# A change to a kernel

A Trainium2 kernel in raw Bass. Each change is traced through the code before it is run; then its result is given, and at the end why.

## The inputs

From the reference program:

~~~python
kernel_name = 'mk_seq_postln_d1_jaxref_r4_d7de12'
~~~

The reference program's inputs, by name, type and shape:

~~~text
L0_attn_x: float32 [1, 2048, 1024]
L0_attn_Wqkv: float32 [1024, 768]
L0_attn_bqkv: float32 [768]
L0_attn_Wo: float32 [256, 1024]
L0_attn_bo: float32 [1024]
L0_ffn_gate_qweight: int32 [128, 2752]
L0_ffn_gate_scales: float32 [8, 2752]
L0_ffn_gate_qzeros: int32 [8, 344]
L0_ffn_gate_g_idx: int32 [1024]
L0_ffn_up_qweight: int32 [128, 2752]
L0_ffn_up_scales: float32 [8, 2752]
L0_ffn_up_qzeros: int32 [8, 344]
L0_ffn_up_g_idx: int32 [1024]
L0_ffn_down_qweight: int32 [344, 1024]
L0_ffn_down_scales: float32 [21, 1024]
L0_ffn_down_qzeros: int32 [21, 128]
L0_ffn_down_g_idx: int32 [2752]
~~~

## The kernel

This version passes the check below. Parts that the changes do not touch are left out, as marked.

~~~python
import numpy as np
import concourse.bass as bass
from concourse import mybir
from concourse.alu_op_type import AluOpType as ALU
ACT = mybir.ActivationFunctionType
F32 = mybir.dt.float32
F32R = mybir.dt.float32r
BF16 = mybir.dt.bfloat16
I32 = mybir.dt.int32
AX_X = mybir.AxisListType.X
P = 128
BANK = 512
TOKENS, HID, HEAD, INTER = 2048, 1024, 256, 2752
PACK, BITS = 8, 4
# ... lines 15 to 17 left out
TT = CHUNK // P
KT = HID // P
HT = HEAD // P
NKEY = TOKENS // P
KB = TOKENS // BANK
NH = HID // BANK
HALF = TOKENS // 2
HALVES = TOKENS // HALF
HC = HALF // BANK
HTT = HALF // P
PAIR = 2 * P
PAIRS = -(-INTER // PAIR)
INTER_PAD = PAIRS * PAIR
GROUPS_IN = HID // 128
GROUPS_DOWN = INTER // 128
BLOCKS = PAIRS + 1
ROW_IN = PAIR + PAIR // 2
ROW_DOWN = HID + HID // 2
QUAD = 4
UNIT = QUAD * PAIR
assert UNIT == HID and QUAD * ROW_IN == ROW_DOWN
SBUF_FIRST = 16512
class Map:
    def __init__(self, nc, at):
        self.nc, self.at = nc, at
    def put(self, name, shape, dtype):
        t = self.nc.alloc_sbuf_tensor_at(name, shape, dtype, offset=self.at)
        self.at += -(-int(np.prod(shape[1:])) * (2 if dtype == BF16 else 4) // 32) * 32
        assert self.at <= self.nc.sbuf_usable_end, (name, self.at)
        return t
class Steps:
    def __init__(self, eng, sem, value):
        self.eng, self.sem, self.value = eng, sem, value
    def mark(self, ins):
        ins.then_inc(self.sem, 1)
        self.value = self.value + 1
    def wait(self):
        self.eng.wait_ge(self.sem, self.value)
# ... lines 56 to 63 left out
def phase_qkv(nc, d, ps, keep, sem):
# ... lines 65 to 86 left out
    tab_in, tab_out, z_done = sem("a_tab_in"), sem("a_tab_out"), sem("a_z_done")
# ... lines 88 to 92 left out
    whi_done, wlo_done = sem("a_whi_done"), sem("a_wlo_done")
    xhi_done, xlo_done = sem("a_xhi_done"), sem("a_xlo_done")
# ... lines 95 to 104 left out
    def unpack_zeros(dve, step):
        for n, (name, groups) in enumerate((("gate", GROUPS_IN), ("up", GROUPS_IN), ("down", GROUPS_DOWN))):
            words = zp[name].shape[1]
            if n:
                dve.wait_ge(z_done, n)
            for j in range(PACK):
                ins = dve.tensor_scalar(znib[0:groups, 0:words, j], zp[name][0:groups, :], BITS * j, 15,
                                        ALU.logical_shift_right, ALU.bitwise_and)
            step.mark(ins)
            step.wait()
            dve.tensor_scalar(zbf[name][0:groups, :], znib[0:groups, 0:words, :].rearrange("g w j -> g (w j)"),
                              1.0, None, ALU.add).then_inc(z_done, 1)
    def form_rows(dve, step):
        for name, groups, stride in (("gate", GROUPS_IN, BLOCKS), ("up", GROUPS_IN, BLOCKS), ("down", GROUPS_DOWN, 1)):
            g, out = g_idx[name], keep["row_" + name]
            a, b = gi_a[:, 0:g.shape[1]], gi_b[:, 0:g.shape[1]]
            for make in (lambda: dve.tensor_copy(a, g[:, :]),
                         lambda: dve.tensor_scalar(b, a, 0.0, float(groups), ALU.is_lt, ALU.mult),
                         lambda: dve.tensor_tensor(b, a, b, ALU.add),
                         lambda: dve.tensor_scalar(a, b, 0.0, float(groups - 1), ALU.max, ALU.min),
                         lambda: dve.tensor_scalar(out, a, float(stride), None, ALU.mult)):
                step.mark(make())
                step.wait()
    with nc.Block() as block:
# ... lines 129 to 148 left out
        def _(pool):
            for name, groups in (("gate", GROUPS_IN), ("up", GROUPS_IN), ("down", GROUPS_DOWN)):
                pool.dma_start(zp[name][0:groups, :], d["zeros_" + name]).then_inc(tab_in, 16)
                pool.dma_start(g_idx[name][:, :], d["g_idx_" + name]).then_inc(tab_in, 16)
            for name in ("gate", "up"):
                tab = d["table_" + name].rearrange("(g b) w -> g b w", b=BLOCKS)
                src = d["scales_" + name].rearrange("g (b n) -> g b n", n=PAIR)
                pool.dma_start(tab[:, 0:PAIRS, 0:PAIR], src).then_inc(tab_out, 16)
                pool.dma_start(tab[:, PAIRS:BLOCKS, 0:PAIR], src[:, 0:1, :]).then_inc(tab_out, 16)
            pool.dma_start(d["table_down"][:, 0:HID], d["scales_down"]).then_inc(tab_out, 16)
# ... lines 159 to 163 left out
            for n, name in enumerate(("gate", "up")):
                pool.wait_ge(z_done, n + 1)
                tab = d["table_" + name].rearrange("(g b) w -> g b w", b=BLOCKS)
                src = zbf[name][0:GROUPS_IN, :].bitcast(F32).rearrange("g (b n) -> g b n", n=PAIR // 2)
                pool.dma_start(tab[:, 0:PAIRS, PAIR:ROW_IN], src).then_inc(tab_out, 16)
                pool.dma_start(tab[:, PAIRS:BLOCKS, PAIR:ROW_IN], src[:, 0:1, :]).then_inc(tab_out, 16)
# ... lines 170 to 174 left out
        def _(act):
            for k in range(KT):
                act.wait_ge(w_in[k], 16)
                act.activation(w_hi[:, k, :], w_f32[:, k, :], ACT.Copy).then_inc(whi_done, 1)
# ... lines 179 to 181 left out
            def chunk(c, fetch):
                for f in range(4):
# ... lines 184 to 189 left out
                    act.activation(out, ps[:, f, :], ACT.Identity, bias=bias_col[:, f:f + 1]).then_inc(qkhi_done, 1)
                if fetch:
                    for k in range(KT):
                        act.wait_ge(x_in[k], 16 * c + 32)
                        if k < KT - 1:
                            act.wait_ge(x_used, (KT - 1) * c + k + 1)
# ... lines 196 to 207 left out
        def _(dve):
            dve.sem_inc(qklo_done, 4)
            dve.sem_inc(v_done, TT)
            for k in range(KT):
                dve.wait_ge(whi_done, k + 1)
                dve.tensor_tensor(w_lo[:, k, :], w_f32[:, k, :], w_hi[:, k, :].bitcast(F32), ALU.subtract
                                  ).then_inc(wlo_done, 1)
# ... lines 215 to 220 stand in the diff
                    dve.wait_ge(qkhi_done, 4 * c + f + 1)
                    if f < HT:
                        hi, lo = q_hl[:, 0, f, :], q_hl[:, 1, f, :]
                    else:
                        hi, lo = (t[:, f - HT, bass.ts(c, CHUNK)] for t in (k_hi, k_lo))
                    dve.scalar_tensor_tensor(out=lo, in0=ps[:, f, :], scalar=bias_col[:, f:f + 1], in1=hi.bitcast(F32),
                                             op0=ALU.add, op1=ALU.subtract).then_inc(qklo_done, 1)
                if fetch:
                    for k in range(KT):
                        dve.wait_ge(xhi_done, KT * (c + 1) + k + 1)
                        dve.tensor_tensor(x_lo[:, k, :], x_f32[:, k, :], x_hi[:, k, :].bitcast(F32), ALU.subtract
                                          ).then_inc(xlo_done, 1)
                for t in range(TT):
                    dve.wait_ge(v_ready, TT * c + t + 1)
                    dve.wait_ge(vlo_done, TT * c + t + 1)
                    dve.tensor_tensor(v_f32[:, t, :], ps[:, 4 + t, 0:HEAD], bias_v[:, :], ALU.add).then_inc(v_done, 1)
                for t in range(TT):
                    dve.wait_ge(vhi_done, TT * c + t + 1)
                    tile = bass.ds(c * TT + t, 1)
                    dve.tensor_tensor(v_lo[:, tile, :].rearrange("p a h -> p (a h)"), v_f32[:, t, :],
                                      v_hi[:, tile, :].rearrange("p a h -> p (a h)").bitcast(F32), ALU.subtract
                                      ).then_inc(vlo_done, 1)
            dve.sem_inc(vlo_done, TT)
# ... lines 244 to 253 stand in the diff
                for k in range(KT):
                    pe.wait_ge(wlo_done, k + 1)
                    pe.wait_ge(xlo_done, KT * c + k + 1)
                    for f in range(4):
# ... lines 258 to 264 left out
                for k in range(KT):
                    for t in range(TT):
# ... lines 267 to 271 left out
                        if k == KT - 1 and t < TT - 1:
                            mm.then_inc(v_ready, 1)
                    mm.then_inc(x_used if k < KT - 1 else v_ready, 1)
def layer_norm_steps(dve, keep, x, stats, mv, step, var_done):
    for h in range(NH):
        ins = dve.bn_stats(stats[:, h, :], x[:, h * BANK:(h + 1) * BANK])
# ... lines 278 to 289 stand in the diff
    o_hi, o_lo = m.put("b_o_hi", [P, HT, CHUNK], F32R), m.put("b_o_lo", [P, HT, CHUNK], F32R)
    x = m.put("b_x", [P, TT, HID], F32)
    neg_max, neg_bias = m.put("b_neg_max", [P, TT], F32), m.put("b_neg_bias", [P, TT], F32)
# ... lines 293 to 298 stand in the diff
    x_in = [sem(f"b_x_in{t}") for t in range(TT)]
    x1_out = [sem(f"b_x1_out{t}") for t in range(TT)]
    wohi_done, wolo_done = sem("b_wohi_done"), sem("b_wolo_done")
    scores_ready = sem("b_scores_ready")
# ... lines 303 to 307 left out
    bo_added, var_done, rstd_done, x1_done = (sem(n) for n in ("b_bo_added", "b_var_done", "b_rstd_done", "b_x1_done"))
    step_sem, eps_sem = sem("b_step"), sem("b_eps_step")
    x_tiles = d["x"].rearrange("(n p) h -> n p h", p=P)
    x1_tiles = d["x1_scratch"].rearrange("(n p) h -> n p h", p=P)
    with nc.Block() as block:
        @block.sync
        def _(sp):
            sp.dma_start(wo_f32[:, :, :], d["Wo"].rearrange("(h p) n -> p h n", p=P)).then_inc(wo_in, 16)
# ... lines 316 to 321 stand in the diff
                    sp.dma_start(x[:, t, :], x_tiles[c * TT + t]).then_inc(x_in[t], 16)
# ... lines 323 to 332 stand in the diff
                    pool.wait_ge(x_in[t], 16 * c + 16)
                    pool.tensor_tensor(out=x[:, t, :], in0=x[:, t, :], in1=bo[:, :], op=ALU.add).then_inc(bo_added, 1)
                for t in range(TT):
                    wait_apart(pool, keep, var_done, TT * c + t + 1)
                    pool.tensor_scalar(var_eps[:, t:t + 1], mv[:, t, 1:2], EPS, None, ALU.add).then_inc(eps_sem, 1)
                    pool.wait_ge(eps_sem, TT * c + t + 1)
                    pool.tensor_tensor(out=rstd[:, t:t + 1], in0=var_eps[:, t:t + 1], in1=keep["minus_half"][:, 0:1],
                                       op=ALU.pow).then_inc(rstd_done, 1)
        @block.scalar
        def _(act):
            act.wait_ge(wo_in, 32)
            for h in range(HT):
                act.activation(wo_hi[:, h, :], wo_f32[:, h, :], ACT.Copy).then_inc(wohi_done, 1)
            with act.Fori(0, CHUNKS) as c:
                act.wait_ge(scores_ready, TT * c + TT)
                act.dma_start(q_hl[:, :, :, :].rearrange("p s h t -> p (s h t)").bitcast(F32), d["q_scratch"][c]
                              ).then_inc(q_in, 16)
# ... lines 350 to 355 left out
                for k in range(NKEY):
# ... lines 357 to 359 left out
                    act.activation(pt_hi[:, k % RING, :], ps[:, k % 2, :], ACT.Copy).then_inc(pthi_done, 1)
                for h in range(HT):
                    act.wait_ge(o_ready, c + 1)
                    act.activation(o_hi[:, h, :], ps[:, 2 + h, :], ACT.Copy).then_inc(ohi_done, 1)
        @block.vector
        def _(dve):
# ... lines 366 to 370 left out
            STEPS = 2 * TT + 1
            with dve.Fori(0, CHUNKS) as c:
                step = Steps(dve, step_sem, STEPS * c)
                for t in range(TT):
# ... lines 375 to 378 left out
                    step.wait()
                    dve.tensor_scalar(neg_bias[:, t:t + 1], neg_max[:, t:t + 1], scale, None, ALU.mult
                                      ).then_inc(bias_ready, 1)
                for k in range(NKEY):
                    dve.wait_ge(pthi_done, NKEY * c + k + 1)
                    dve.tensor_tensor(pt_lo[:, k % RING, :], ps[:, k % 2, :], pt_hi[:, k % RING, :].bitcast(F32),
                                      ALU.subtract).then_inc(ptlo_done, 1)
                for h in range(HT):
                    dve.wait_ge(ohi_done, HT * c + h + 1)
# ... lines 388 to 390 left out
                step.wait()
                def normalise(t):
                    dve.wait_ge(rstd_done, TT * c + t + 1)
                    dve.tensor_scalar(x[:, t, :], x[:, t, :], mv[:, t, 0:1], rstd[:, t:t + 1], ALU.subtract, ALU.mult
                                      ).then_inc(x1_done, 1)
                for t in range(TT):
                    dve.wait_ge(proj_ready, TT * c + t + 1)
                    dve.wait_ge(bo_added, TT * c + t + 1)
                    bank = 4 + NH * (t % 2)
                    dve.scalar_tensor_tensor(out=x[:, t, :], in0=ps[:, bank:bank + NH, :].rearrange("p b n -> p (b n)"),
                                             scalar=row_inv[:, t:t + 1], in1=x[:, t, :], op0=ALU.mult, op1=ALU.add
                                             ).then_inc(proj_added, 1)
                    dve.wait_ge(proj_added, TT * c + TT + t + 1)
                    layer_norm_steps(dve, keep, x[:, t, :], stats, mv[:, t, :], step, var_done)
# ... lines 405 to 410 stand in the diff
            pe.wait_ge(keep["const"], 3)
            with pe.Fori(0, CHUNKS) as c:
                pe.wait_ge(q_in, 16 * c + 16)
                for t in range(TT):
# ... lines 415 to 424 left out
                def turn(k):
                    if k == 0:
                        pe.wait_ge(exp_done, TT * c + TT)
                    if k >= 2:
                        pe.wait_ge(ptlo_done, NKEY * c + k - 1)
                    for t in range(TT):
                        tr = pe.transpose(ps[:, k % 2, t * P:(t + 1) * P], prob[:, t, k * P:(k + 1) * P],
                                          keep["ident"][:, :])
                    tr.then_inc(pt_ready, 1)
# ... lines 434 to 444 left out
                pe.wait_ge(wolo_done, HT)
                pe.wait_ge(olo_done, HT * c + HT)
                for t in range(TT):
                    if t >= 2:
                        pe.wait_ge(proj_added, TT * c + TT + t - 1)
                    for n in range(NH):
                        for h in range(HT):
                            lhs = [o[:, h, t * P:(t + 1) * P] for o in (o_hi, o_lo)]
                            rhs = [w[:, h, n * BANK:(n + 1) * BANK] for w in (wo_hi, wo_lo)]
                            mm = three_pass(pe, ps[:, 4 + NH * (t % 2) + n, :], lhs, rhs, h == 0, h == HT - 1)
# ... lines 455 to 488 stand in the diff
    silu_done, h_made, hhi_done, hlo_done = sem("c_silu_done"), sem("c_h_made"), sem("c_hhi_done"), sem("c_hlo_done")
    acc_done = sem("c_acc_done")
    var_done, rstd_done, x2_done = sem("c_var_done"), sem("c_rstd_done"), sem("c_x2_done")
# ... lines 492 to 504 stand in the diff
                body(h, p, p + h * PAIRS, False)
            body(h, PAIRS - 1, h * PAIRS + PAIRS - 1, True)
            yield h
    def more(h, last):
        return not (last and h == HALVES - 1)
# ... lines 510 to 547 stand in the diff
                for t in range(HTT):
                    sp.wait_ge(x2_done, HTT * h + t + 1)
                    sp.dma_start(out_tiles[h, t], acc[:, t, :]).then_inc(out_done[t], 16)
                for t in range(HTT):
                    sp.wait_ge(out_done[t], 16 * (h + 1))
                    if h < HALVES - 1:
# ... lines 554 to 598 stand in the diff
                    pool.wait_ge(eps_step, HTT * h + t + 1)
                    pool.tensor_tensor(out=rstd[:, t:t + 1], in0=var_eps[:, t:t + 1], in1=keep["minus_half"][:, 0:1],
                                       op=ALU.pow).then_inc(rstd_done, 1)
        @block.scalar
        def _(act):
            def in_hi_unit(n, w, half):
                out = in_hi[:, w, QUAD * half:QUAD * (half + 1), :].rearrange("p i n -> p (i n)")
                act.wait_ge(w_made, n + 1)
                act.activation(out, wt[:, half, :], ACT.Copy).then_inc(whi_done, 1)
            def x_hi_quad(h, k, bank):
                act.wait_ge(xt_ready, XT * h + k + 1)
                t, quad = k // 2, k % 2
                act.activation(x_hi[:, QUAD * quad:QUAD * (quad + 1), t * P:(t + 1) * P],
                               ps[:, bank, :].rearrange("p (i t) -> p i t", t=P), ACT.Copy).then_inc(xhi_done, 1)
            def body(h, p, g, last):
                for b in range(BLK):
# ... lines 615 to 617 left out
                    act.activation(silu[:, b, :], ps[:, b, :], ACT.Silu).then_inc(silu_done, 1)
                    if b < 2:
                        act.wait_ge(w_made, unit(g, DN0 + b) + 1)
                        act.wait_ge(down_ready, g * DN + DN)
                        act.activation(dn_hi[:, b, :], wt[:, b, :], ACT.Copy).then_inc(whi_done, 1)
# ... lines 623 to 626 left out
                if more(h, last):
                    act.wait_ge(gate_ready, g * BLK + BLK)
                    in_hi_unit(unit(g, GA), 0, 0)
                h_high(0)
                if more(h, last):
                    in_hi_unit(unit(g, GB), 0, 1)
                for b in range(1, BLK):
                    h_high(b)
# ... lines 635 to 691 stand in the diff
            def in_low(n, w, half):
                hi, lo = (t[:, w, QUAD * half:QUAD * (half + 1), :].rearrange("p i n -> p (i n)") for t in (in_hi, in_lo))
                w_low(n, half, hi, lo)
            def x_low_quad(h, k, bank):
                dve.wait_ge(xhi_done, XT * h + k + 1)
                t, quad = k // 2, k % 2
# ... lines 698 to 703 stand in the diff
                    dve.wait_ge(up_ready, g * BLK + b + 1)
                    dve.wait_ge(silu_done, g * BLK + b + 1)
                    if b >= 2:
                        dve.wait_ge(hlo_done, g * BLK + b - 1)
                    dve.tensor_tensor(h_f32[:, b % 2, :], silu[:, b, :], ps[:, 4 + b, :], ALU.mult).then_inc(h_made, 1)
                def h_low(b):
                    dve.wait_ge(hhi_done, g * BLK + b + 1)
                    hi, lo = (t[:, b // HC, (b % HC) * BANK:(b % HC + 1) * BANK] for t in (h_hi, h_lo))
                    dve.tensor_tensor(lo, h_f32[:, b % 2, :], hi.bitcast(F32), ALU.subtract).then_inc(hlo_done, 1)
                def add(n):
                    t, b = n // NH, n % NH
                    part = acc[:, t, b * BANK:(b + 1) * BANK]
                    dve.wait_ge(down_ready, g * DN + DN + n + 1)
                    if b == 0:
                        dve.wait_ge(acc_in[t], 16 * (h + 1))
                    bank = (4 * t + b) % 8 if turned else n % 8
                    dve.tensor_tensor(part, ps[:, bank, :], part, ALU.add).then_inc(acc_done, 1)
                def add_tile(t):
                    for n in range(NH * t, NH * t + NH):
                        add(n)
                    if turned:
# ... lines 725 to 740 stand in the diff
                    in_low(unit(g, GB), 0, 1)
                h_low(1)
                h_make(2)
                h_low(2)
# ... lines 745 to 791 stand in the diff
                t, quad = k // 2, k % 2
                if quad == 0:
                    pe.wait_ge(ring_in[t % 2], 16 * (HTT // 2 * h + t // 2 + 1))
                cols = x_ring[:, t % 2, :].rearrange("p (r i) -> p i r", i=PACK)
                for i in range(QUAD):
                    tr = pe.transpose(ps[:, bank, i * P:(i + 1) * P], cols[:, QUAD * quad + i, :], keep["ident"][:, :])
                tr.then_inc(xt_ready, 1)
            def body(h, p, g, last):
                turned = last and h < HALVES - 1
                for w, ready in ((0, gate_ready), (1, up_ready)):
                    for j in range(2):
                        for c in range(HC):
# ... lines 804 to 809 stand in the diff
                                mm = three_pass(pe, ps[:, 4 * w + b, :], (in_hi[:, w, i, cols], in_lo[:, w, i, cols]),
                                                (x_hi[:, i, toks], x_lo[:, i, toks]), i == 0, i == KT - 1)
                            mm.then_inc(ready, 1)
                pe.wait_ge(wlo_done, unit(g, DN1) + 1)
                for t in range(HTT):
                    if t % TT == 0:
                        pe.wait_ge(hlo_done, g * BLK + HC + t // TT + 1)
                    for b in range(NH):
# ... lines 818 to 823 left out
                        else:
                            pe.wait_ge(acc_done, g * DN + DN + (n - 4 if turned else n - 8) + 1)
# ... lines 826 to 830 left out
                    if turned:
                        for k in (2 * t, 2 * t + 1):
                            if t == 0:
                                pe.wait_ge(silu_done, g * BLK + x_bank(k) + 1)
                            elif t == 1:
                                pe.wait_ge(h_made, g * BLK + BLK + x_bank(k) - 4 + 1)
                            else:
                                pe.wait_ge(xlo_done, XT * (h + 1) + k - 4 + 1)
                            turn(h + 1, k, x_bank(k))
# ... lines 840 to 852 stand in the diff
    d["out"] = out
    sems = {}
    def sem(name):
        sems[name] = nc.alloc_semaphore(name)
        return sems[name]
    d["q_scratch"] = nc.dram_tensor("q_scratch", (CHUNKS, P, 2 * HT * CHUNK), F32).ap()
    d["x1_scratch"] = nc.dram_tensor("x1_scratch", (TOKENS, HID), F32).ap()
    d["table_gate"] = nc.dram_tensor("table_gate", (GROUPS_IN * BLOCKS, ROW_IN), F32).ap()
    d["table_up"] = nc.dram_tensor("table_up", (GROUPS_IN * BLOCKS, ROW_IN), F32).ap()
    d["table_down"] = nc.dram_tensor("table_down", (GROUPS_DOWN, ROW_DOWN), F32).ap()
    m = Map(nc, SBUF_FIRST)
    ident, minus_half = m.put("ident", [P, P], F32), m.put("minus_half", [P, 1], F32)
    keep = {"ident": ident, "minus_half": minus_half, "const": sem("const")}
    for name, n in (("gate", KT), ("up", KT), ("down", 2 * PAIRS)):
        keep["row_" + name] = m.put("row_" + name, [P, n], I32)[:, :]
    keep["end_const"] = m.at
    for name in ("k_hi", "k_lo"):
        keep[name] = m.put(name, [P, HT, TOKENS], F32R)
    for name in ("v_hi", "v_lo"):
        keep[name] = m.put(name, [P, NKEY, HEAD], F32R)
# ... lines 873 to 880 stand in the diff
    out = out.transpose(1, 0, 2)
    return np.ascontiguousarray(np.concatenate([out, out[:wrap]]))
def _wide(a, n, axis):
    shape = list(a.shape)
    shape[axis] = n
# ... lines 886 to 888 left out
def kernel(**inputs):
# ... lines 890 to 893 left out
    q_down = _wide(a["ffn_down_qweight"], (PAIRS + 1) * PAIR // PACK, 0)
    q_down[PAIRS * PAIR // PACK:] = q_down[:PAIR // PACK]
    arrays = {
# ... lines 897 to 915 left out
        "shift": np.tile(np.arange(0, 32, BITS, dtype=np.int32), P // PACK).reshape(P, 1),
# ... lines 917 to 924 left out
~~~

## The check

Each version is built for the chip and then run in the instruction-level simulator with its race detector on. The run must end, and the outputs must be finite and agree with the reference within bounds. A version can fail by a data race, a semaphore race, a deadlock, NaN or inf, wrong values, a read of memory that it has not written, or a refusal by the build. The simulator fills memory that was never written with NaN and refuses most reads of bytes that still belong to an earlier tile. The race detector takes semaphore waits and drains, with what follows from them, as order. Queue order serves between TensorE's matmuls and transposes, except in the row-tile case below; on another engine it does not order a compute instruction's write after an earlier compute instruction's read, whatever the distance. It also counts as data races, when nothing orders them, two engines on one PSUM bank and 32-partition quadrant, reads included; two matmuls from different row tiles of one tiling mode into one bank and quadrant; and two Pool instructions in which different Q7 cores both read or both write the same 16 partitions, the cores being counted from each operand's start partition. A wait on an engine's compute instruction covers its earlier compute instructions. Most reads of SBUF or PSUM bytes last written under another tensor's name are refused, padding included.

## Change 1, to the kernel above

~~~diff
--- before.py
+++ after.py
@@ -215,6 +215,10 @@
                 dve.wait_ge(xhi_done, k + 1)
                 dve.tensor_tensor(x_lo[:, k, :], x_f32[:, k, :], x_hi[:, k, :].bitcast(F32), ALU.subtract
                                   ).then_inc(xlo_done, 1)
+            dve.wait_ge(tab_in, 16 * 6)
+            step = Steps(dve, sem("a_step"), 0)
+            unpack_zeros(dve, step)
+            form_rows(dve, step)
             dve.wait_ge(bias_in, 32)
             def chunk(c, fetch):
                 for f in range(4):
@@ -244,10 +248,6 @@
             with dve.Fori(0, CHUNKS - 1) as c:
                 chunk(c, True)
             chunk(CHUNKS - 1, False)
-            dve.wait_ge(tab_in, 16 * 6)
-            step = Steps(dve, sem("a_step"), 0)
-            unpack_zeros(dve, step)
-            form_rows(dve, step)
         @block.tensor
         def _(pe):
             with pe.Fori(0, CHUNKS) as c:
@@ -278,12 +278,12 @@
     step.mark(ins)
     wait_apart(dve, keep, step.sem, step.value)
     dve.bn_aggr(mv, stats[:, :, :].rearrange("p h s -> p (h s)")).then_inc(var_done, 1)
-def phase_attention(nc, d, ps, keep, sem):
+def phase_attention(nc, d, ps, keep, sem, feed):
     m = Map(nc, keep["end"])
-    wo_f32 = m.put("b_wo_f32", [P, HT, HID], F32)
     wo_hi, wo_lo = m.put("b_wo_hi", [P, HT, HID], F32R), m.put("b_wo_lo", [P, HT, HID], F32R)
     bo = m.put("b_bo", [P, HID], F32)
     q_hl = m.put("b_q_hl", [P, 2, HT, CHUNK], F32R)
+    wo_f32 = Map(nc, m.at).put("b_wo_f32", [P, HT, HID], F32)
     prob = m.put("b_prob", [P, TT, TOKENS], F32)
     RING = 4
     pt_hi, pt_lo = m.put("b_pt_hi", [P, RING, CHUNK], F32R), m.put("b_pt_lo", [P, RING, CHUNK], F32R)
@@ -293,6 +293,7 @@
     row_sum, row_inv = m.put("b_row_sum", [P, TT], F32), m.put("b_row_inv", [P, TT], F32)
     stats = m.put("b_stats", [P, NH, 6], F32)
     mv, var_eps, rstd = m.put("b_mv", [P, TT, 2], F32), m.put("b_var_eps", [P, TT], F32), m.put("b_rstd", [P, TT], F32)
+    assert m.at <= feed.start
     k_hi, k_lo, v_hi, v_lo = keep["k_hi"], keep["k_lo"], keep["v_hi"], keep["v_lo"]
     scale = float(HEAD) ** -0.5
     wo_in, q_in = sem("b_wo_in"), sem("b_q_in")
@@ -316,6 +317,11 @@
             sp.dma_start(bo[:, :], d["bo"].to_broadcast([P, HID])).then_inc(wo_in, 16)
             for t in range(TT):
                 sp.sem_inc(x1_out[t], 16)
+            sp.dma_start(feed.shift[:, :], d["shift"]).then_inc(feed.shift_in, 16)
+            for w in range(2):
+                feed.load_in(sp, w, 0)
+            for t in range(2):
+                feed.load_dn(sp, t, 0)
             with sp.Fori(0, CHUNKS) as c:
                 for t in range(TT):
                     sp.wait_ge(x1_out[t], 16 * c + 16)
@@ -323,10 +329,17 @@
                 for t in range(TT):
                     sp.wait_ge(x1_done, TT * c + t + 1)
                     sp.dma_start(x1_tiles[c * TT + t], x[:, t, :]).then_inc(x1_out[t], 16)
+            for t in range(2):
+                feed.load_ring(sp, 0, t)
             for t in range(TT):
                 sp.wait_ge(x1_out[t], 16 * (CHUNKS + 1))
         @block.gpsimd
         def _(pool):
+            rows = Steps(pool, feed.row_step, 0)
+            feed.first_rows(pool, rows)
+            rows.wait()
+            for half in range(2):
+                feed.gather_in(pool, 0, half)
             pool.wait_ge(wo_in, 32)
             with pool.Fori(0, CHUNKS) as c:
                 for t in range(TT):
@@ -405,6 +418,9 @@
                     if t:
                         normalise(t - 1)
                 normalise(TT - 1)
+            dve.wait_ge(feed.shift_in, 16)
+            for half in range(2):
+                feed.unpack(dve, half, half, 16 * QUAD, 0, 0)
         @block.tensor
         def _(pe):
             pe.sem_inc(scores_ready, TT)
@@ -455,34 +471,95 @@
                     mm.then_inc(proj_ready, 1)
 DN0, DN1, GA, GB, UA, UB = range(6)
 UNITS = 6
-def phase_mlp(nc, d, ps, keep, sem):
+PRO = 4
+def unit(g, u):
+    return g * UNITS + (PRO + u)
+class Feed:
+    def __init__(self, nc, d, keep, sem):
+        self.d, self.keep = d, keep
+        words = ROW_DOWN * 2 + UNIT * 2 + PAIR * 2 + HID * 2 + 2 * HC * BANK + 2 * KT + 8 + 8
+        self.start = (nc.sbuf_usable_end - 4 * words) // 32 * 32 - 32
+        m = Map(nc, self.start)
+        self.sz = m.put("f_sz", [P, 2, ROW_DOWN], F32)
+        self.wt = m.put("f_wt", [P, 2, UNIT], F32)
+        self.q_in = m.put("f_q_in", [P, 2, PAIR], I32)
+        self.q_dn = m.put("f_q_dn", [P, 2, HID], I32)
+        self.silu = m.put("f_silu", [P, 2 * HC, BANK], F32)
+        self.x_ring = self.silu[:, :, :].rearrange("p (s n) t -> p s (n t)", s=2)
+        self.cur_in = m.put("f_cur_in", [P, 2, KT], I32)
+        self.cur_dn = m.put("f_cur_dn", [P, 2], I32)
+        self.shift = m.put("f_shift", [P, 1], I32)
+        self.shift_in = sem("f_shift_in")
+        self.qin_in = [sem(f"f_qin_in{w}") for w in range(2)]
+        self.qdn_in = [sem(f"f_qdn_in{t}") for t in range(2)]
+        self.sz_in = [sem(f"f_sz_in{s}") for s in range(2)]
+        self.ring_in = [sem(f"f_ring_in{s}") for s in range(2)]
+        self.row_step, self.unit_step = sem("f_row_step"), sem("f_unit_step")
+        self.w_made, self.wlo_done = sem("f_w_made"), sem("f_wlo_done")
+        self.qdn_src = d["q_down"].rearrange("(t r) n -> t r n", r=P // PACK)
+        self.x1_tiles = d["x1_scratch"].rearrange("(h n p) c -> h n p c", h=HALVES, p=P)
+    def load_in(self, sp, w, blk):
+        sp.dma_start(self.q_in[:, w, :], self.d[("q_gate", "q_up")[w]][blk]).then_inc(self.qin_in[w], 16)
+    def load_dn(self, sp, t, blk):
+        src = self.qdn_src[2 * blk + t].unsqueeze(1).to_broadcast([P // PACK, PACK, HID])
+        sp.dma_start(self.q_dn[:, t, :], src).then_inc(self.qdn_in[t], 16)
+    def load_ring(self, sp, h, t):
+        sp.dma_start(self.x_ring[:, t % 2, :], self.x1_tiles[h, t]).then_inc(self.ring_in[t % 2], 16)
+    def first_rows(self, pool, step):
+        for w, name in enumerate(("gate", "up")):
+            ins = pool.tensor_copy(self.cur_in[:, w, :], self.keep["row_" + name])
+        step.mark(ins)
+    def gather(self, pool, slot, part, table, rows, width):
+        pool.indirect_dma_start(out=self.sz[:, slot, part * width:(part + 1) * width], out_offset=None, in_=table,
+                                in_offset=bass.IndirectOffsetOnAxis(ap=rows, axis=0)).then_inc(self.sz_in[slot], 16)
+    def gather_in(self, pool, w, half):
+        for i in range(QUAD):
+            rows = self.cur_in[:, w, QUAD * half + i:QUAD * half + i + 1]
+            self.gather(pool, half, i, self.d[("table_gate", "table_up")[w]], rows, ROW_IN)
+    def gather_dn(self, pool, t):
+        self.gather(pool, t, 0, self.d["table_down"], self.cur_dn[:, t:t + 1], ROW_DOWN)
+    def unpack(self, dve, n, slot, landed, w, g):
+        step = Steps(dve, self.unit_step, n * 2)
+        val, sz = self.wt[:, slot, :], self.sz[:, slot, :]
+        if not (isinstance(n, int) and n < 2):
+            dve.wait_ge(self.wlo_done, n - 1)
+        if w is None:
+            dve.wait_ge(self.qdn_in[slot], g * 16 + 16)
+            ins = dve.tensor_scalar(val.bitcast(I32), self.q_dn[:, slot, :], self.shift[:, 0:1], 15,
+                                    ALU.logical_shift_right, ALU.bitwise_and)
+            ints, scale, zero = val.bitcast(I32), sz[:, 0:HID], sz.bitcast(BF16)[:, 2 * HID:3 * HID]
+        else:
+            dve.wait_ge(self.qin_in[w], g * 16 + 16)
+            for i in range(QUAD):
+                ins = dve.tensor_scalar(val.bitcast(I32)[:, i * PAIR:(i + 1) * PAIR], self.q_in[:, w, :],
+                                        BITS * (QUAD * slot + i), 15, ALU.logical_shift_right, ALU.bitwise_and)
+            ints = val.bitcast(I32).rearrange("p (i n) -> p i n", i=QUAD)
+            val = val.rearrange("p (i n) -> p i n", i=QUAD)
+            scale = sz.rearrange("p (i w) -> p i w", i=QUAD)[:, :, 0:PAIR]
+            zero = sz.bitcast(BF16).rearrange("p (i w) -> p i w", i=QUAD)[:, :, 2 * PAIR:3 * PAIR]
+        step.mark(ins)
+        step.wait()
+        dve.wait_ge(self.sz_in[slot], landed)
+        step.mark(dve.tensor_tensor(val, ints, zero, ALU.subtract))
+        step.wait()
+        dve.tensor_tensor(val, val, scale, ALU.mult).then_inc(self.w_made, 1)
+def phase_mlp(nc, d, ps, keep, sem, feed):
     m = Map(nc, keep["end_const"])
     x_hi, x_lo = m.put("c_x_hi", [P, KT, HALF], F32R), m.put("c_x_lo", [P, KT, HALF], F32R)
     acc = m.put("c_acc", [P, HTT, HID], F32)
     in_hi, in_lo = m.put("c_in_hi", [P, 2, KT, PAIR], F32R), m.put("c_in_lo", [P, 2, KT, PAIR], F32R)
     dn_hi, dn_lo = m.put("c_dn_hi", [P, 2, HID], F32R), m.put("c_dn_lo", [P, 2, HID], F32R)
     h_hi, h_lo = m.put("c_h_hi", [P, 2, HALF], F32R), m.put("c_h_lo", [P, 2, HALF], F32R)
-    silu = m.put("c_silu", [P, 2 * HC, BANK], F32)
-    x_ring = silu[:, :, :].rearrange("p (s n) t -> p s (n t)", s=2)
     h_f32 = m.put("c_h_f32", [P, 2, BANK], F32)
-    sz = m.put("c_sz", [P, 2, ROW_DOWN], F32)
-    wt = m.put("c_wt", [P, 2, UNIT], F32)
-    q_in = m.put("c_q_in", [P, 2, PAIR], I32)
-    q_dn = m.put("c_q_dn", [P, 2, HID], I32)
-    cur_in = m.put("c_cur_in", [P, 2, KT], I32)
-    cur_dn = m.put("c_cur_dn", [P, 2], I32)
-    shift = m.put("c_shift", [P, 1], I32)
     stats = m.put("c_stats", [P, HTT, NH, 6], F32)
     mv, var_eps, rstd = m.put("c_mv", [P, HTT, 2], F32), m.put("c_var_eps", [P, HTT], F32), m.put("c_rstd", [P, HTT], F32)
-    shift_in = sem("c_shift_in")
-    qin_in = [sem(f"c_qin_in{w}") for w in range(2)]
-    qdn_in = [sem(f"c_qdn_in{t}") for t in range(2)]
-    sz_in = [sem(f"c_sz_in{s}") for s in range(2)]
-    ring_in = [sem(f"c_ring_in{s}") for s in range(2)]
+    assert m.at <= feed.start
+    silu, x_ring, wt = feed.silu, feed.x_ring, feed.wt
+    ring_in, sz_in, row_step, unit_step, w_made, wlo_done = (
+        feed.ring_in, feed.sz_in, feed.row_step, feed.unit_step, feed.w_made, feed.wlo_done)
     acc_in = [sem(f"c_acc_in{t}") for t in range(HTT)]
     out_done = [sem(f"c_out_done{t}") for t in range(HTT)]
-    row_step, unit_step, ln_step, eps_step = sem("c_row_step"), sem("c_unit_step"), sem("c_ln_step"), sem("c_eps_step")
-    w_made, whi_done, wlo_done = sem("c_w_made"), sem("c_whi_done"), sem("c_wlo_done")
+    ln_step, eps_step, whi_done = sem("c_ln_step"), sem("c_eps_step"), sem("c_whi_done")
     xt_ready, xhi_done, xlo_done = sem("c_xt_ready"), sem("c_xhi_done"), sem("c_xlo_done")
     gate_ready, up_ready = sem("c_gate_ready"), sem("c_up_ready")
     down_ready = sem("c_down_ready")
@@ -492,13 +569,9 @@
     BLK = 2 * HC
     DN = HTT * NH
     XT = HTT * 2
-    PRO = 4
     assert BLK == 4 and DN == 16
-    def unit(g, u):
-        return g * UNITS + (PRO + u)
     x1_tiles = d["x1_scratch"].rearrange("(h n p) c -> h n p c", h=HALVES, p=P)
     out_tiles = d["out"].rearrange("(h n p) c -> h n p c", h=HALVES, p=P)
-    qdn_src = d["q_down"].rearrange("(t r) n -> t r n", r=P // PACK)
     def halves(eng, body):
         for h in range(HALVES):
             with eng.Fori(0, PAIRS - 1) as p:
@@ -510,38 +583,28 @@
     with nc.Block() as block:
         @block.sync
         def _(sp):
-            def load_in(w, blk):
-                sp.dma_start(q_in[:, w, :], d[("q_gate", "q_up")[w]][blk]).then_inc(qin_in[w], 16)
-            def load_dn(t, blk):
-                sp.dma_start(q_dn[:, t, :], qdn_src[2 * blk + t].unsqueeze(1).to_broadcast([P // PACK, PACK, HID])
-                             ).then_inc(qdn_in[t], 16)
-            def load_ring(h):
-                for t in range(HTT):
-                    if t >= 2:
-                        sp.wait_ge(xt_ready, XT * h + 2 * (t - 2) + 2)
-                    sp.dma_start(x_ring[:, t % 2, :], x1_tiles[h, t]).then_inc(ring_in[t % 2], 16)
             def body(h, p, g, last):
                 if more(h, last):
                     for t in range(2):
                         sp.wait_ge(unit_step, unit(g, DN0 + t) * 2 + 1)
-                        load_dn(t, p + 1)
+                        feed.load_dn(sp, t, p + 1)
                     sp.wait_ge(unit_step, unit(g, GB) * 2 + 1)
-                    load_in(0, p + 2)
+                    feed.load_in(sp, 0, p + 2)
                     if last:
                         sp.wait_ge(h_made, g * BLK + 2 * BLK)
-                        load_ring(h + 1)
+                        for t in range(HTT):
+                            if t >= 2:
+                                sp.wait_ge(xt_ready, XT * (h + 1) + 2 * (t - 2) + 2)
+                            feed.load_ring(sp, h + 1, t)
                     sp.wait_ge(unit_step, unit(g, UB) * 2 + 1)
-                    load_in(1, p + 2)
-            sp.dma_start(shift[:, :], d["shift"]).then_inc(shift_in, 16)
-            load_in(0, 0)
-            load_in(1, 0)
-            load_ring(0)
+                    feed.load_in(sp, 1, p + 2)
+            for t in range(2, HTT):
+                sp.wait_ge(xt_ready, 2 * (t - 2) + 2)
+                feed.load_ring(sp, 0, t)
             sp.wait_ge(unit_step, 2 * 1 + 1)
-            load_in(0, 1)
+            feed.load_in(sp, 0, 1)
             sp.wait_ge(unit_step, 2 * 3 + 1)
-            load_in(1, 1)
-            for t in range(2):
-                load_dn(t, 0)
+            feed.load_in(sp, 1, 1)
             for t in range(HTT):
                 sp.dma_start(acc[:, t, :], x1_tiles[0, t]).then_inc(acc_in[t], 16)
             for h in halves(sp, body):
@@ -554,45 +617,29 @@
                         sp.dma_start(acc[:, t, :], x1_tiles[h + 1, t]).then_inc(acc_in[t], 16)
         @block.gpsimd
         def _(pool):
-            def gather(slot, part, table, rows, width):
-                pool.indirect_dma_start(out=sz[:, slot, part * width:(part + 1) * width], out_offset=None, in_=table,
-                                        in_offset=bass.IndirectOffsetOnAxis(ap=rows, axis=0)).then_inc(sz_in[slot], 16)
-            def gather_in(w, half):
-                for i in range(QUAD):
-                    rows = cur_in[:, w, QUAD * half + i:QUAD * half + i + 1]
-                    gather(half, i, d[("table_gate", "table_up")[w]], rows, ROW_IN)
-            def first_rows(step):
-                for w, name in enumerate(("gate", "up")):
-                    ins = pool.tensor_copy(cur_in[:, w, :], keep["row_" + name])
-                step.mark(ins)
             def body(h, p, g, last):
                 step = Steps(pool, row_step, g * 2 + (h + 1))
                 for s in range(2):
                     pool.wait_ge(sz_in[s], g * (16 + 128) + 128)
-                step.mark(pool.tensor_copy(cur_dn[:, :], keep["row_down"][:, bass.ts(p, 2)]))
-                step.mark(pool.tensor_scalar(cur_in[:, :, :], cur_in[:, :, :], 1.0, None, ALU.add))
+                step.mark(pool.tensor_copy(feed.cur_dn[:, :], keep["row_down"][:, bass.ts(p, 2)]))
+                step.mark(pool.tensor_scalar(feed.cur_in[:, :, :], feed.cur_in[:, :, :], 1.0, None, ALU.add))
                 step.wait()
                 for t in range(2):
                     wait_apart(pool, keep, w_made, unit(g, DN0 + t) - 1)
-                    gather(t, 0, d["table_down"], cur_dn[:, t:t + 1], ROW_DOWN)
+                    feed.gather_dn(pool, t)
                 if more(h, last):
                     for w in range(2):
                         for half in range(2):
                             wait_apart(pool, keep, w_made, unit(g, GA + 2 * w + half) - 1)
-                            gather_in(w, half)
-            first = Steps(pool, row_step, 0)
-            first_rows(first)
-            first.wait()
-            for w in range(2):
-                for half in range(2):
-                    if w:
-                        pool.wait_ge(w_made, 2 * w + half - 1)
-                    gather_in(w, half)
+                            feed.gather_in(pool, w, half)
+            for half in range(2):
+                pool.wait_ge(w_made, 2 + half - 1)
+                feed.gather_in(pool, 1, half)
             for h in halves(pool, body):
                 if h < HALVES - 1:
                     for s in range(2):
                         pool.wait_ge(sz_in[s], (h + 1) * PAIRS * (16 + 128) + 128)
-                    first_rows(Steps(pool, row_step, 2 * PAIRS * (h + 1) + h + 1))
+                    feed.first_rows(pool, Steps(pool, row_step, 2 * PAIRS * (h + 1) + h + 1))
                 for t in range(HTT):
                     pool.wait_ge(var_done, HTT * h + t + 1)
                     pool.tensor_scalar(var_eps[:, t:t + 1], mv[:, t, 1:2], EPS, None, ALU.add).then_inc(eps_step, 1)
@@ -635,57 +682,22 @@
                 turned = last and h < HALVES - 1
                 if more(h, last):
                     if turned:
-                        for k in range(4):
+                        for k in range(XT):
                             x_hi_quad(h + 1, k, x_bank(k))
                     act.wait_ge(up_ready, g * BLK + BLK)
                     in_hi_unit(unit(g, UA), 1, 0)
-                    if turned:
-                        for k in range(4, 8):
-                            x_hi_quad(h + 1, k, x_bank(k))
                     in_hi_unit(unit(g, UB), 1, 1)
-                    if turned:
-                        for k in range(8, XT):
-                            x_hi_quad(h + 1, k, x_bank(k))
             act.sem_inc(h_made, BLK)
             in_hi_unit(0, 0, 0)
             in_hi_unit(1, 0, 1)
-            for k in range(12):
-                x_hi_quad(0, k, k % 8)
+            for k in range(XT):
+                x_hi_quad(0, k, x0_bank(k))
             in_hi_unit(2, 1, 0)
-            for k in range(12, XT):
-                x_hi_quad(0, k, k % 8)
             in_hi_unit(3, 1, 1)
             for h in halves(act, body):
                 pass
         @block.vector
         def _(dve):
-            def unpack(n, slot, landed, w=None, g=None):
-                step = Steps(dve, unit_step, n * 2)
-                ints = wt[:, slot, :].bitcast(I32)
-                if not (isinstance(n, int) and n < 2):
-                    dve.wait_ge(wlo_done, n - 1)
-                if w is None:
-                    dve.wait_ge(qdn_in[slot], g * 16 + 16)
-                    ins = dve.tensor_scalar(ints, q_dn[:, slot, :], shift[:, 0:1], 15,
-                                            ALU.logical_shift_right, ALU.bitwise_and)
-                    zero, scl = sz[:, slot, :].bitcast(BF16)[:, 2 * HID:3 * HID], sz[:, slot, 0:HID]
-                    val, ints2 = wt[:, slot, :], ints
-                else:
-                    dve.wait_ge(qin_in[w], g * 16 + 16)
-                    for i in range(QUAD):
-                        ins = dve.tensor_scalar(ints[:, i * PAIR:(i + 1) * PAIR], q_in[:, w, :],
-                                                BITS * (QUAD * slot + i), 15, ALU.logical_shift_right, ALU.bitwise_and)
-                    quad = sz[:, slot, :].rearrange("p (i w) -> p i w", i=QUAD)
-                    zero = sz[:, slot, :].bitcast(BF16).rearrange("p (i w) -> p i w", i=QUAD)[:, :, 2 * PAIR:3 * PAIR]
-                    scl = quad[:, :, 0:PAIR]
-                    val = wt[:, slot, :].rearrange("p (i n) -> p i n", i=QUAD)
-                    ints2 = ints.rearrange("p (i n) -> p i n", i=QUAD)
-                step.mark(ins)
-                step.wait()
-                dve.wait_ge(sz_in[slot], landed)
-                step.mark(dve.tensor_tensor(val, ints2, zero, ALU.subtract))
-                step.wait()
-                dve.tensor_tensor(val, val, scl, ALU.mult).then_inc(w_made, 1)
             def w_low(n, slot, hi, lo):
                 dve.wait_ge(whi_done, n + 1)
                 dve.tensor_tensor(lo, wt[:, slot, :], hi.bitcast(F32), ALU.subtract).then_inc(wlo_done, 1)
@@ -698,6 +710,17 @@
                 hi, lo = (x[:, QUAD * quad:QUAD * (quad + 1), t * P:(t + 1) * P] for x in (x_hi, x_lo))
                 dve.tensor_tensor(lo, ps[:, bank, :].rearrange("p (i t) -> p i t", t=P), hi.bitcast(F32), ALU.subtract
                                   ).then_inc(xlo_done, 1)
+            def second_norm(h):
+                step = Steps(dve, ln_step, HTT * h)
+                def norm(t):
+                    if t < HTT:
+                        dve.wait_ge(acc_done, DN * (PAIRS * (h + 1) - 1) + DN + NH * (t + 1))
+                        layer_norm_steps(dve, keep, acc[:, t, :], stats[:, t, :, :], mv[:, t, :], step, var_done)
+                    if t:
+                        dve.wait_ge(rstd_done, HTT * h + t)
+                        dve.tensor_scalar(acc[:, t - 1, :], acc[:, t - 1, :], mv[:, t - 1, 0:1], rstd[:, t - 1:t],
+                                          ALU.subtract, ALU.mult).then_inc(x2_done, 1)
+                return norm
             def body(h, p, g, last):
                 turned = last and h < HALVES - 1
                 def h_make(b):
@@ -725,16 +748,16 @@
                         for k in (2 * t, 2 * t + 1):
                             x_low_quad(h + 1, k, x_bank(k))
                 landed = g * (16 + 128) + 128
-                unpack(unit(g, DN0), 0, landed + 16, g=g)
-                unpack(unit(g, DN1), 1, landed + 16, g=g)
+                feed.unpack(dve, unit(g, DN0), 0, landed + 16, None, g)
+                feed.unpack(dve, unit(g, DN1), 1, landed + 16, None, g)
                 w_low(unit(g, DN0), 0, dn_hi[:, 0, :], dn_lo[:, 0, :])
                 w_low(unit(g, DN1), 1, dn_hi[:, 1, :], dn_lo[:, 1, :])
                 if more(h, last):
-                    unpack(unit(g, GA), 0, landed + 80, 0, g + 1)
+                    feed.unpack(dve, unit(g, GA), 0, landed + 80, 0, g + 1)
                 h_make(0)
                 if more(h, last):
                     in_low(unit(g, GA), 0, 0)
-                    unpack(unit(g, GB), 1, landed + 80, 0, g + 1)
+                    feed.unpack(dve, unit(g, GB), 1, landed + 80, 0, g + 1)
                 h_make(1)
                 h_low(0)
                 if more(h, last):
@@ -745,47 +768,41 @@
                 h_make(3)
                 h_low(3)
                 if more(h, last):
-                    unpack(unit(g, UA), 0, landed + 144, 1, g + 1)
-                    add_tile(0)
-                    add_tile(1)
+                    if turned:
+                        for t in range(HTT):
+                            add_tile(t)
+                    feed.unpack(dve, unit(g, UA), 0, landed + 144, 1, g + 1)
+                    if not turned:
+                        add_tile(0)
+                        add_tile(1)
                     in_low(unit(g, UA), 1, 0)
-                    unpack(unit(g, UB), 1, landed + 144, 1, g + 1)
-                    add_tile(2)
-                    add_tile(3)
+                    feed.unpack(dve, unit(g, UB), 1, landed + 144, 1, g + 1)
+                    if not turned:
+                        add_tile(2)
+                        add_tile(3)
                     in_low(unit(g, UB), 1, 1)
-                    for t in range(4, HTT):
+                    for t in range(4, 0 if turned else HTT):
                         add_tile(t)
                 else:
+                    norm = second_norm(h)
                     for t in range(HTT):
                         add_tile(t)
+                        norm(t)
+                    norm(HTT)
             dve.sem_inc(acc_done, DN)
-            dve.wait_ge(shift_in, 16)
-            unpack(0, 0, 64, 0, 0)
-            unpack(1, 1, 64, 0, 0)
             in_low(0, 0, 0)
             in_low(1, 0, 1)
-            for k in range(8):
-                x_low_quad(0, k, k % 8)
-            unpack(2, 0, 128, 1, 0)
-            for k in range(8, 12):
-                x_low_quad(0, k, k % 8)
+            for k in range(XT):
+                x_low_quad(0, k, x0_bank(k))
+            feed.unpack(dve, 2, 0, 128, 1, 0)
             in_low(2, 1, 0)
-            unpack(3, 1, 128, 1, 0)
-            for k in range(12, XT):
-                x_low_quad(0, k, k % 8)
+            feed.unpack(dve, 3, 1, 128, 1, 0)
             in_low(3, 1, 1)
             for h in halves(dve, body):
-                step = Steps(dve, ln_step, HTT * h)
-                def normalise(t):
-                    dve.wait_ge(rstd_done, HTT * h + t + 1)
-                    dve.tensor_scalar(acc[:, t, :], acc[:, t, :], mv[:, t, 0:1], rstd[:, t:t + 1], ALU.subtract, ALU.mult
-                                      ).then_inc(x2_done, 1)
-                for t in range(HTT):
-                    dve.wait_ge(acc_done, DN * PAIRS * (h + 1) + DN)
-                    layer_norm_steps(dve, keep, acc[:, t, :], stats[:, t, :, :], mv[:, t, :], step, var_done)
-                    if t:
-                        normalise(t - 1)
-                normalise(HTT - 1)
+                if h < HALVES - 1:
+                    norm = second_norm(h)
+                    for t in range(HTT + 1):
+                        norm(t)
         @block.tensor
         def _(pe):
             def turn(h, k, bank):
@@ -804,6 +821,8 @@
                             b = HC * j + c
                             pe.wait_ge(acc_done, g * DN + 8 + 4 * w + b + 1)
                             for i in range(KT):
+                                if i == 0 and b < HC and w == 0:
+                                    pe.wait_ge(xlo_done, XT * h + 2 * TT * (c + 1))
                                 if b == 0 and i % QUAD == 0:
                                     pe.wait_ge(wlo_done, g * UNITS + 2 * w + i // QUAD + 1)
                                 cols, toks = slice(j * P, (j + 1) * P), slice(c * BANK, (c + 1) * BANK)
@@ -840,13 +859,13 @@
             pe.sem_inc(down_ready, DN)
             for k in range(XT):
                 if k >= 8:
-                    pe.wait_ge(xlo_done, k - 8 + 1)
-                turn(0, k, k % 8)
-            pe.wait_ge(xlo_done, XT)
+                    pe.wait_ge(xlo_done, k - 4 + 1)
+                turn(0, k, x0_bank(k))
             for h in halves(pe, body):
                 if h < HALVES - 1:
-                    pe.wait_ge(xlo_done, XT * (h + 2))
                     pe.wait_ge(acc_done, DN * PAIRS * (h + 1) + DN)
+def x0_bank(k):
+    return k if k < 8 else 4 + k % 4
 def x_bank(k):
     return (4 * (k // 2) + 2 + k % 2) % 8
 def build(nc, d, out):
@@ -873,8 +892,9 @@
     keep["end"] = m.at
     with nc.psum_tensor("ps", [P, 8, BANK], F32) as ps:
         phase_qkv(nc, d, ps, keep, sem)
-        phase_attention(nc, d, ps, keep, sem)
-        phase_mlp(nc, d, ps, keep, sem)
+        feed = Feed(nc, d, keep, sem)
+        phase_attention(nc, d, ps, keep, sem, feed)
+        phase_mlp(nc, d, ps, keep, sem, feed)
 def _blocks(a, wrap):
     out = np.zeros((P, PAIRS, PAIR), a.dtype)
     out.reshape(P, INTER_PAD)[:, :INTER] = a
~~~

### Trace

1. Hunks in order.
 - Phase A DVE: the `tab_in` wait, `a_step`, `unpack_zeros` and `form_rows` move from after the chunks to before them. They touch `znib`, `zbf`, `gi_a`, `gi_b`, `row_*`.
 - Phase B map: `wo_f32` shares its start with `prob`; `assert m.at <= feed.start`.
 - Phase B SP: loads of `shift`, `q_in`, `q_dn`, later ring tiles 0 and 1. Pool: `first_rows`, 8 gathers into `sz`. DVE: units 0 and 1 unpacked at the end.
 - `Feed`: the buffers `sz, wt, q_in, q_dn, silu/x_ring, cur_*, shift` and their semaphores.
 - Phase C SP and Pool: a shorter prologue. ACT: all x quads come before UA. DVE: `second_norm`, turned adds before UA. PE: `xlo_done` waits move into the body, `x0_bank` replaces `k % 8`, and `xlo_done, XT*(h+2)` goes.

2. Space. `end_const` = 16512+512+32+32+32+96 = 17216 (PAIRS = 11). K and V take 65536, so `end` = 82752. Feed words = 3072+2048+512+2048+2048+16+8+8 = 9760, or 39040 bytes. Its puts are 12288+8192+2048+8192+8192+64+32+32 = 39040, the same. Phase B, with CHUNK 512 as one bank: 16384 (wo) + 4096 + 8192 + 32768 (prob) + 16384 (pt) + 8192 (o) + 16384 (x) + 288 small = 102688, ending at 185440. Phase C: 65536+32768+32768+16384+16384+4096+512 = 168448, ending at 185664. With trn2's 224 KiB active, 229376, `feed.start` is about 190,300, leaving about 4,800 and about 4,600 bytes. The old phase C ended at 224704 and built, so the usable end is at least that. The new layout needs about 32 bytes more than the old one, and by the margins above both asserts hold.

3. `wo_f32` under `prob`. ACT reads `wo_f32` for `wo_hi`; DVE reads it for `wo_lo` (its lines are left out; PE needs `wolo_done, HT`). ACT writes `prob` after the DVE's `neg_bias`, marked by `bias_ready`. Could the exp overwrite early? Its wait is in lines 350 to 355, left out, but its bias operand comes from that DVE instruction. A wait on it covers the earlier `wo_lo`, which itself follows `wohi_done`. `wo_f32` is not read after that. Nothing printed contradicts the order.

4. Phase A move. `form_rows` needs `tab_in` 96 = six Pool DMAs of 16, all issued at block start. `z_done` 1 and 2 are awaited before `znib` is reused. Each row step is followed by `step.wait()`. Can it deadlock? Pool issues the table loads with no dependence on chunks, so no. Do `znib` and `zbf` share bytes with something live? The visible phase A shapes sum to about 136 KB above 82752, and adding `znib` and three `zbf` tables would pass 229376, so some sharing exists. If the shared bytes were `w_f32`, the first `znib` write would follow DVE reads with no wait back to DVE. Lines 65 to 86, which fix the addresses, are left out. This stays an open risk and is not a finding.

5. Phase B feed writers. `row_gate` and `row_up` are written in phase A, and the block boundary separates them from `first_rows`. `rows.wait()` at 1 covers both copies, then four gathers per slot give `sz_in[s]` = 64. DVE waits `16 * QUAD` = 64. `qin_in[0]` reaches 16 from `load_in(sp, 0, 0)`. Unit 0 takes `unit_step` 0 to 2 and unit 1 takes 2 to 4; `w_made` = 2. Both have `n < 2`, so no `wlo_done` wait is needed. Operands are SBUF int32, bf16 and fp32 as before, on an engine that may read them. The end of the table writes is in left-out Pool lines 170 to 174.

6. Ring tiles 0 and 1 in B read `x1_scratch` rows 0 to 255, written at c=0, t=0 and 1. `x1_out[t]` starts at 16; at c=1 SP waits 32, so the c=0 stores have landed before the ring loads are issued. The loads land in `f_silu`, above phase B's end. PE waits `ring_in[t%2]` at 16.

7. Phase C prologue, counts. SP waits `xt_ready` 2, 4, ..., 12 for tiles 2 to 7; each frees slot t%2. PE turns 0 to 7 fill banks 0 to 7. k=8 uses bank 4 after `xlo_done` 5 (k=4 read); k=11 uses bank 7 after 8; k=12 uses bank 4 after 9; k=15 uses bank 7 after 12. DVE's low read follows ACT's high read, so both readers are covered. ACT needs only `w_made` 2 before the quads, DVE only `whi_done` 2, already reachable. No cycle.

8. The gate's first trip, h=0, g=0: c=0 waits `xlo_done` 0+2*4*1 = 8, which is quads 0 to 7, tokens 0 to 511, and frees banks 0 to 3. c=1 waits 16. j=1 and the up banks 4 to 7 come later on PE, after 16. Silu overwrites `x_ring`: does a transpose still read it? ACT waits `gate_ready`, and that wait covers PE's earlier transposes. Closed.

9. Pool prologue: part w=1 waits `w_made` 1 and 2, giving `sz_in` 128 per slot. Unpack 2 needs 128, `qin_in[1]` 16 and `wlo_done` 1. SP's `unit_step` 3 is already passed; 7 comes from unit 3. `row_step` is 1 at g=0 and 23 after eleven bodies, equal to 2*11+0+1.

10. Turned body, g=10. PE does down tile t, then turns 2t and 2t+1 in banks 2,3 or 6,7; down uses 0,1,4,5. k=4 waits `xlo_done` 17, which DVE gives in `add_tile(0)` after down n=0,1. DVE no longer needs UA before the adds, and ACT does every quad before waiting for `w_made` of UA. SP loads ring tiles after `h_made`, and its `load_in(1, ...)` for the following block comes later; UA's q words were loaded earlier. No engine waits for one behind it. `range(4, 0)` is empty, as the adds are done.

11. Start of h=1. PE waits `acc_done` 192, then xlo 16+8 = 24 for c=0 and 32 for c=1. Bank 0 and bank 1 had down sums, freed by 192; banks 2, 3, 6, 7 held quads and are written only after 32. The removed wait is replaced.

12. `second_norm`. h=0, t=0 waits 16*10+16+2 = 178; g=10's adds 0 and 1 raise 176 to 178. t=7 waits 192. h=1: 352+2(t+1), last 368 = 16+352. Normalise t-1 waits `rstd_done` 8h+t, which Pool gives after `var_done`; Pool has left its body by then without needing DVE's later work. Stats of h=1 follow h=0's aggregates through `var_done`, Pool and `rstd_done`. `mv` rewriting follows x2_done, the store, and `acc_in[t]` 32. DVE rewrites `acc[t-1]` after its step wait covered `bn_stats`.

13. Weighing. Nothing printed yields a race, cycle or wrong count. The riskiest new access is the gate matmul starting before all x quads are split; `pe.wait_ge(xlo_done, XT * h + 2 * TT * (c + 1))` closes it. The remaining doubt is where phase A's `znib` and `zbf` lie; if they share `w_f32`, a data race would come first. The forecast is a pass.

Verdict before the run: it passes the check (chance of passing: 70 in 100).

### Result

The version failed with a data race.

~~~text
RaceCondition: Single-core race (core 0)
WRITE(a_znib_77) without proper synchronization with prior op READ(a_w_f32_58) which is DVE instruction #1, but this WRITE is only synchronized with DVE instructions through #0.
Prior Instruction I-401 : DVE TensorTensor wait:S[a_whi_done]>=1 out=[dt.float32r@a_w_lo_60_set:[[6144, 128], [1, 768]]] in=[dt.float32@a_w_f32_58_set:[[6144, 128], [1, 768]], dt.float32@a_w_hi_59_set:[[6144, 128], [1, 768]]] op=AluOpType.subtract  update:S[a_wlo_done]++1
Current Instruction I-433 : DVE TensorScalarPtr wait:S[a_tab_in]>=96 out=[dt.int32@a_znib_77_set:[[2816, 8], [8, 352]]] in=[dt.int32@a_zp_gate_68_set:[[352, 8], [1, 352]], 0, 15] op0=AluOpType.logical_shift_right reverse0=False op1=AluOpType.bitwise_and reverse1=False apply_transpose=False is_tensor_scalar_addr=False is_scalar_tensor_tensor=False is_tensor_tensor_scan=False negate_second_output=False 
~~~

## Trying a fix

Step 4 left this open: `a_znib_77` shares bytes with `a_w_f32_58`. I-433 waits only for `a_tab_in` 96, so I-401, DVE #1, stays uncovered. The moved `unpack_zeros` needs `wlo_done` at `KT` first; a wait there keeps the move.

~~~diff
--- before.py
+++ after.py
@@ -216,4 +216,5 @@
                 dve.tensor_tensor(x_lo[:, k, :], x_f32[:, k, :], x_hi[:, k, :].bitcast(F32), ALU.subtract
                                   ).then_inc(xlo_done, 1)
+            dve.wait_ge(wlo_done, KT)
             dve.wait_ge(tab_in, 16 * 6)
             step = Steps(dve, sem("a_step"), 0)
~~~

`wlo_done` reaches `KT` = 8 from the eight subtractions already issued, so the wait ends and covers every DVE read of `w_f32`; those followed `whi_done`, which covers ACT. `znib` (11264 bytes) and the three `zbf` tables (13312) sum to 24576, exactly the size of `w_f32`, so they likely fit it. The places of `gi_a` and `gi_b` are not printed, and a later phase may hide a fault. A pass is likelier than not. Chance of passing: 80 in 100.

The patched version passed the check.

The pass confirms the cause: with the wait on `wlo_done` the reported race is gone and none follows; the patched version was not run on a chip. It cures the fault in the order the check counts and keeps the whole move. Where `zbf`, `gi_a` and `gi_b` lie remained a guess at left-out lines, as its "likely" and "not printed" admit.

## Why change 1 failed

The deciding rule comes from the check's description: outside TensorE, queue order does not order a compute instruction's write after an earlier compute instruction's read. `tab_in` counts only Pool's DMAs. In the passing kernel the block stood after all chunks, where DVE had waited on `v_ready`, behind PE matmuls that had waited on `wlo_done`.

On a chip, harm is unlikely. The Trainium skill's PSUM page calls VectorE's queue strict FIFO, and an `x_lo` subtract stands between the last `w_f32` read and the first `znib` write. The skill's measured same-engine hazard is a read after a write and vanishes with one intervening op (not run).

The trace in hindsight. Step 4 met the real place and stopped. It named `w_f32` as the case with "no wait back to DVE", then called it "an open risk and is not a finding"; step 13 forecast a pass on that. Step 13 also named the gate matmul as the riskiest new access; the riskiest was the `znib` write that step 4 had left open.

The step assumed that some harmless host for `znib` was possible. Its own sum argues against that. The large visible buffers (`w_f32`, `w_hi`, `w_lo`, the `x` triple, `q_hl`, `v_f32`) are all used before or during the chunks. `w_hi`, `w_lo` and the `x` triple are live or already filled when the moved block runs, so a write there would damage them or lack a wait. `w_f32`, the one already dead, was last read by DVE with no wait following. `q_hl` and `v_f32` are filled only in the chunks, but with 8192 and 4096 bytes neither alone can hold the 11264 bytes of `znib`. Side by side their 12288 bytes could, so the exclusion is not complete. `znib` and the three `zbf` tables together take 24576 bytes, just the size of `w_f32`. So a fault could be forecast as likely without the exact address. The `.then_inc(wlo_done, 1)` a few lines above the moved block was printed, and no printed DVE line of the failing version waits on it.

Recomputed, the feed space of step 2, the `xlo_done` values of steps 7, 8 and 11 and the `acc_done` values of step 12 hold, and the pass of the patched version contradicts none of them.

To carry over. When a block that writes scratch is moved earlier on one engine, list what may share its bytes and find the wait that covers the last reads there, the same engine's own reads included (TensorE apart). If the space sum forces sharing, test each possible host before closing the step.
